# A change to a kernel

A Trainium2 kernel in raw Bass. Each change is traced through the code before it is run; then its result is given, and at the end why.

## The inputs

From the reference program:

~~~python
kernel_name = 'mk_adj_resnorm_d4_adj_r2_8dc669'
~~~

The reference program's inputs, by name, type and shape:

~~~text
x: float32 [32, 256, 256]
adj: float32 [32, 256, 256]
nodemask: bool [32, 256]
L0_gnn_W: float32 [256, 512]
L1_gnn_W1: float32 [256, 256]
L1_gnn_b1: float32 [256]
L1_gnn_W2: float32 [256, 256]
L1_gnn_b2: float32 [256]
L1_gnn_W3: float32 [256, 256]
L1_gnn_b3: float32 [256]
L2_gnn_W_qkv: float32 [256, 1536]
L2_gnn_W_out: float32 [512, 256]
L2_gnn_b_out: float32 [256]
L3_gnn_W_qk: float32 [128, 256]
L3_gnn_W_v: float32 [256, 256]
~~~

## The kernel

This version passes the check below. Parts that the changes do not touch are left out, as marked.

~~~python
from contextlib import ExitStack
import numpy as np
import concourse.bass as bass
from concourse import mybir
F32 = mybir.dt.float32
F32R = mybir.dt.float32r
ALU = mybir.AluOpType
ACT = mybir.ActivationFunctionType
AX = mybir.AxisListType
def graph_blocks_kernel(nc, x_d, adj_d, nodemask, xT_d, adjT_d, w0_d, w123_d, L1_b1, L1_b2, L1_b3, wqkv_d, wout_d,
                        L2_bout, w3_d, out):
    G, N, F = out.shape
    P = 128
    NT = N // P
# ... lines 15 to 25 left out
    HALF = 16
# ... lines 27 to 29 left out
    with ctx:
        def sb(name, shape, dt=F32):
            return ctx.enter_context(nc.sbuf_tensor(name, shape, dt))
        def sem(name):
            return ctx.enter_context(nc.semaphore(name))
        def sems(name, n=2):
            return [sem(f"{name}_{i}") for i in range(n)]
# ... lines 37 to 58 left out
        adj_sb = sb("adj_sb", [P, 2, NT, N])
        xT_sb = sb("xT_sb", [P, 2, FT, N])
        adjT_sb = sb("adjT_sb", [P, 2, NT, N])
        exp_adj = sb("exp_adj", [P, NT, N])
        adj_junk = sb("adj_junk", [P, NT, N])
        deg = sb("deg", [P, NT])
# ... lines 65 to 75 stand in the diff
        x1_b3 = sb("x1_b3", [P, NT, F])
# ... lines 77 to 84 left out
        qkT = [sb(f"qkT_{s}", [P, 2, 2, N + HALF], F32R)[:, :, :, 0:N] for s in "hl"]
        prob = work[:, 0].rearrange("p (a i h j) -> p a i h j", a=2, i=NT, h=2)
        shift = sb("shift", [P, 2, 2, NT])
        psum_exp = sb("psum_exp", [P, 2, 2, NT])
        rsum = sb("rsum", [P, 2, 2, NT])
        probT = work[:, 1].rearrange("p (a h j i) -> p a h j i", a=2, h=2, j=NT)
        sb("space_2", [P, HALF // 2])
# ... lines 92 to 138 left out
        PROBT = ((6, 1), (7, 6), (2, 3), (5, 0))
        PV = (6, 7, 1, 0)
        MASK = 0
        def bank(n):
            return psum[:, n]
        def bank2(n):
            return psum[:, n:n + 2]
        def halves(ap):
            return ap.rearrange("p (a b) -> p a b", a=2)
        dma_w0, dma_w123 = sems("dma_w0"), sems("dma_w123", 3)
        (dma_mask, dma_w3, dma_wqkv, dma_wout, dma_biases) = (
# ... lines 150 to 156 stand in the diff
            sem(n) for n in ("pe_mask", "pe_w0", "pe_w3", "pe_xT", "pe_adjT", "pe_sup0", "pe_self", "pe_agg",
                             "pe_gcn", "pe_x2T", "pe_v", "pe_qk", "pe_scores", "pe_probT", "pe_pv",
# ... lines 159 to 178 stand in the diff
        dve_bn, dve_mv = sems("dve_bn", 4), sems("dve_mv", 4)
        def once(g):
            return min(g + 1, G)
        def nth(g, p):
            return min(PAIRS * g + p + 1, PAIRS * G)
        def nth2(g, p, i):
            return min(2 * (PAIRS * g + p) + i + 1, 2 * PAIRS * G)
        def live(g):
            return 0 <= g < G
        def loaded(g):
            return 16 * (g // 2 + 1)
        def reuse(eng, semaphore, n):
            if n > 0:
                eng.wait_ge(semaphore, n)
# ... lines 193 to 267 left out
        def _(pool):
            nc.gpsimd.memset(one[:, :], 1.0)
            nc.gpsimd.memset(eps[:, :], LN_EPS)
            nc.gpsimd.memset(minus_half[:, :], -0.5).then_inc(pool_const, 1)
            nc.gpsimd.memset(ident[:, :], 0.0).then_inc(pool_ident, 1)
            pool.wait_ge(pool_ident, 1)
            nc.gpsimd.affine_select(out=ident[:, :], in_=ident[:, :], compare_op=ALU.not_equal, fill=1.0,
                                    base=0, pattern=[[-1, P]], channel_multiplier=1).then_inc(pool_ident, 1)
            pool.wait_ge(pool_const, 1)
            def norm_rstd(k, g):
                if not live(g):
                    return
                pool.wait_ge(dve_mv[k], once(g))
                nc.gpsimd.tensor_tensor(mv[:, k, :, 1], mv[:, k, :, 1], eps[:, :], ALU.add) \
                    .then_inc(pool_var[k], 1)
# ... lines 283 to 309 stand in the diff
                norm_rstd(3, G - 2)
                norm_rstd(3, G - 1)
# ... lines 312 to 316 left out
        def _(act):
            def copy(dst, src, scale=1.0):
                return nc.scalar.activation(dst, src, ACT.Copy, scale=scale)
            def weight_hi(dst, src):
                return copy(dst, src).then_inc(act_w, 1)
# ... lines 322 to 338 left out
            def masks():
                act.wait_ge(dma_mask, 16)
                copy(mask_all[:, :], mask_all_u8[:, :]).then_inc(act_mask_fp, 1)
# ... lines 342 to 345 left out
            def x_hi(g):
                if not live(g):
                    return
                act.wait_ge(dma_xT[g % 2], loaded(g))
                copy(fT_of(g)[0][:, :, :], xT_sb[:, g % 2]).then_inc(act_xT, 1)
            def adj_hi(g):
                if not live(g):
                    return
                act.wait_ge(dma_adjT[g % 2], loaded(g))
                copy(adjT[0][:, g % ADJS], adjT_sb[:, g % 2]).then_inc(act_adjT, 1)
            def degrees(g):
                if not live(g):
                    return
                act.wait_ge(dma_adj[g % 2], loaded(g))
                reuse(act, dve_rdeg, once(g - 1))
                for t in range(NT):
                    last = nc.scalar.activation(adj_junk[:, t], adj_sb[:, g % 2, t], ACT.Copy,
                                                accum_out=deg[:, t:t + 1])
                last.then_inc(act_deg, 1)
# ... lines 365 to 373 stand in the diff
                    return
                act.wait_ge(dma_mask_row[g % 2], loaded(g))
                if g == 0:
                    act.wait_ge(act_mask, 1)
                for t in range(NT):
                    last = nc.scalar.activation(minus_big[:, g % 2, t], mask_row[:, g % 2], ACT.Copy,
                                                bias=-BIG, scale=big_col[:, t, g:g + 1])
                last.then_inc(act_minus_big, 1)
            def sup0_hi(g):
# ... lines 383 to 388 left out
                else:
                    reuse(act, pe_gcn, once(g - 1))
                    act.wait_ge(pe_sup0, once(g))
                copy(sup_of(g)[0][:, :, :], halves(bank(SUP0))).then_inc(act_sup0, 1)
            def self_copy(g):
# ... lines 394 to 397 left out
                copy(self_part[:, :, :], halves(bank(SELF))).then_inc(act_self, 1)
            def x1_hi(g):
# ... lines 400 to 402 left out
                copy(fT_of(g)[0][:, :, :], x1[:, :, :]).then_inc(act_x1_hi, 1)
            def sup_hi(layer, g):
# ... lines 405 to 407 left out
                copy(sup_of(g)[0][:, :, :], halves(bank(SUP[layer]))).then_inc(act_sup[layer], 1)
# ... lines 409 to 418 left out
            def hidden_hi(layer, g):
# ... lines 420 to 422 left out
                copy(hidT_of(g)[0][:, :, :], hid_of(g)[:, :, :]).then_inc(act_hid_hi[layer], 1)
            def x2_hi(g):
# ... lines 425 to 427 left out
                copy(x2T[0][:, :, :], halves(bank(X2T))).then_inc(act_x2T, 1)
            def values(g):
# ... lines 430 to 432 left out
                copy(v_sb[:, :, :], bank2(VALUES), scale=MIX).then_inc(act_v, 1)
            def qk_hi(g, p):
                if not live(g):
                    return
                act.wait_ge(pe_qk, nth(g, p))
                if p == 2:
                    act.wait_ge(pe_scores, nth(g, p - 2))
                copy(qkT[0][:, p % 2], halves(bank(QK[p]))).then_inc(act_qk, 1)
            def exps(g, p, i):
                if not live(g):
                    return
                act.wait_ge(dve_scores, nth2(g, p, i))
                for h in range(2):
                    last = nc.scalar.activation(prob[:, p % 2, i, h], prob[:, p % 2, i, h], ACT.Exp,
# ... lines 447 to 457 stand in the diff
                act.wait_ge(pe_pv, nth(g, p))
                copy(oT[0][:, p], bank(PV[p])[:, 0:N]).then_inc(act_oT, 1)
            def x3_hi(g):
# ... lines 461 to 463 left out
                copy(x3T[0][:, :, :], halves(bank(X3T))).then_inc(act_x3T, 1)
            def tail_qkv(g):
# ... lines 466 to 468 left out
                copy(qkv3[:, :, :], bank2(PROJ3)[:, :, 0:L3C]).then_inc(act_qkv3, 1)
            def gate_exps(g):
# ... lines 471 to 473 left out
                nc.scalar.activation(gate_exp[:, :], bank(GATE_ROW)[0:1, 0:N], ACT.Exp, bias=gate_shift[:, :],
                                     scale=-1.0, accum_out=gate_sum[:, :]).then_inc(act_gate_exp, 1)
            def gate_column(g):
                if not live(g):
                    return
# ... lines 479 to 490 stand in the diff
                exps(s - 2, 0, 0)
# ... lines 492 to 495 left out
                qk_hi(s - 2, 2)
# ... lines 497 to 516 stand in the diff
                out_hi(s - 2, 0)
# ... lines 518 to 526 left out
            def first_graphs():
# ... lines 528 to 567 left out
                adj_exp(2)
# ... lines 569 to 578 left out
                hidden(1, 1)
# ... lines 580 to 590 stand in the diff
                exps(0, 3, 0)
                out_hi(0, 0)
                sup_hi(0, 2)
                out_hi(0, 1)
# ... lines 595 to 605 stand in the diff
                out_hi(0, 2)
# ... lines 607 to 613 left out
                adj_exp(3)
# ... lines 615 to 620 left out
                sup_hi(2, 2)
# ... lines 622 to 631 stand in the diff
                x1_hi(3)
# ... lines 633 to 637 left out
                qk_hi(2, 0)
# ... lines 639 to 649 stand in the diff
                out_hi(1, 3)
# ... lines 651 to 661 left out
                adj_exp(4)
                sup_hi(2, 3)
                mask_bias(3)
                sup0_hi(4)
# ... lines 666 to 676 stand in the diff
                x1_hi(4)
# ... lines 678 to 682 left out
                sup_hi(0, 4)
# ... lines 684 to 693 stand in the diff
                exps(G - 1, 0, 1)
                out_hi(G - 2, 3)
                exps(G - 1, 1, 0)
# ... lines 697 to 707 stand in the diff
                exps(G - 1, 3, 0)
                values(G - 1)
                exps(G - 1, 3, 1)
# ... lines 711 to 720 stand in the diff
# ... lines 721 to 731 left out
        def _(dve):
            V_ = nc.vector
            def f32(ap):
                return ap.bitcast(F32)
            def lo(dst, src, hi_part):
                return V_.tensor_tensor(dst, src, f32(hi_part), ALU.subtract)
# ... lines 738 to 760 left out
            def norm_stats(k, g):
# ... lines 762 to 765 left out
                if k == 1:
                    dve.wait_ge(dve_x2_pre, once(g))
# ... lines 768 to 779 left out
            def norm_apply(k, g):
# ... lines 781 to 788 left out
                for t in range(NT):
                    last = V_.tensor_scalar(dst[:, t], src[:, t], mv[:, k, t, 0:1], rstd[:, k, t:t + 1],
                                            ALU.subtract, ALU.mult)
# ... lines 792 to 797 left out
            def adj_lo(g):
# ... lines 799 to 801 left out
                lo(adjT[1][:, g % ADJS], adjT_sb[:, g % 2], adjT[0][:, g % ADJS]).then_inc(dve_adjT, 1)
            def degrees(g):
# ... lines 804 to 806 left out
                V_.tensor_scalar(rdeg[:, :], deg[:, :], DEG_EPS, None, ALU.max).then_inc(dve_deg, 1)
                dve.wait_ge(dve_deg, once(g))
                V_.reciprocal(rdeg[:, :], rdeg[:, :]).then_inc(dve_rdeg, 1)
            def adj_sum(g):
# ... lines 811 to 817 stand in the diff
                    return
# ... lines 819 to 825 stand in the diff
                                                   scalar=mask_col[:, t, g:g + 1], in1=exp_adj[:, t],
                                                   op0=ALU.mult, op1=ALU.mult)
                last.then_inc(dve_extra, 1)
            def sup0_lo(g):
# ... lines 830 to 832 left out
                lo(sup_of(g)[1][:, :, :], halves(bank(SUP0)), sup_of(g)[0][:, :, :]).then_inc(dve_sup0, 1)
            def aggregate(g):
# ... lines 835 to 839 left out
                for t in range(NT):
                    last = V_.scalar_tensor_tensor(out=x1_pre[:, t], in0=bank(AGG)[:, t * F:(t + 1) * F],
                                                   scalar=rdeg[:, t:t + 1], in1=self_part[:, t],
                                                   op0=ALU.mult, op1=ALU.add)
                last.then_inc(dve_agg, 1)
            def relu_residual(g):
                if not live(g):
                    return
                dve.wait_ge(dma_x[g % 2], loaded(g))
                dve.wait_ge(dve_agg, once(g))
                V_.scalar_tensor_tensor(out=x1_pre[:, :, :], in0=x1_pre[:, :, :], scalar=0.0, in1=x_sb[:, g % 2],
                                        op0=ALU.max, op1=ALU.add).then_inc(dve_x1_pre, 1)
            def bias_sum(dst, src, row):
                return V_.tensor_tensor(dst, src, row[:, :].unsqueeze(1).broadcast_to([P, NT, F]), ALU.add)
            def x1_bias(g):
# ... lines 855 to 858 left out
                bias_sum(x1_b3[:, :, :], x1[:, :, :], b3_row).then_inc(dve_x1_b3, 1)
            def x2_bias(g):
                if not live(g):
                    return
                bias_sum(x2_bout[:, g % 2], x2[:, :, :], bout_row).then_inc(dve_x2_bout, 1)
            def x1_lo(g):
                if not live(g):
                    return
                dve.wait_ge(act_x1_hi, once(g))
                lo(fT_of(g)[1][:, :, :], x1[:, :, :], fT_of(g)[0][:, :, :]).then_inc(dve_x1_lo, 1)
            def sup_lo(layer, g):
                if not live(g):
                    return
                dve.wait_ge(act_sup[layer], once(g))
                lo(sup_of(g)[1][:, :, :], halves(bank(SUP[layer])), sup_of(g)[0][:, :, :]).then_inc(dve_sup[layer], 1)
            def hidden_lo(layer, g):
                if not live(g):
                    return
                dve.wait_ge(act_hid_hi[layer], once(g))
                lo(hidT_of(g)[1][:, :, :], hid_of(g)[:, :, :], hidT_of(g)[0][:, :, :]).then_inc(dve_hid[layer], 1)
            def gcn_out(g):
# ... lines 880 to 882 left out
                V_.tensor_tensor(x2_pre[:, :, :], halves(bank(GCN)), x1_b3[:, :, :], ALU.add) \
                    .then_inc(dve_x2_pre, 1)
            def x2_lo(g):
                if not live(g):
                    return
                dve.wait_ge(act_x2T, once(g))
                lo(x2T[1][:, :, :], halves(bank(X2T)), x2T[0][:, :, :]).then_inc(dve_x2T, 1)
            def qk_lo(g, p):
                if not live(g):
                    return
                dve.wait_ge(act_qk, nth(g, p))
                lo(qkT[1][:, p % 2], halves(bank(QK[p])), qkT[0][:, p % 2]).then_inc(dve_qk, 1)
            def scores(g, p, i):
                if not live(g):
                    return
                dve.wait_ge(pe_scores, nth(g, p))
                dve.wait_ge(act_minus_big, once(g))
                for h in range(2):
                    last = V_.tensor_tensor_reduce(
                        out=prob[:, p % 2, i, h], in0=bank(SCORES[p] + h)[:, i * N:(i + 1) * N],
                        in1=minus_big[:, g % 2, i], scale=-QK_SCALE, scalar=3.0e38, op0=ALU.add, op1=ALU.min,
                        accum_out=shift[:, p % 2, h, i:i + 1])
                last.then_inc(dve_scores, 1)
            def recip_sums(g, p):
                if not live(g):
                    return
# ... lines 909 to 924 stand in the diff
                dve.wait_ge(act_oT, nth(g, p))
                lo(oT[1][:, p], bank(PV[p])[:, 0:N], oT[0][:, p]).then_inc(dve_oT, 1)
            def attention_out(g):
# ... lines 928 to 930 left out
                dve.wait_ge(dve_x2_bout, once(g))
                V_.tensor_tensor(x3_pre[:, :, :], halves(bank(Y)), x2_bout[:, g % 2], ALU.add) \
                    .then_inc(dve_x3_pre, 1)
            def x3_lo(g):
                if not live(g):
                    return
                dve.wait_ge(act_x3T, once(g))
                lo(x3T[1][:, :, :], halves(bank(X3T)), x3T[0][:, :, :]).then_inc(dve_x3T, 1)
            def tail_k(g):
                if not live(g):
                    return
                dve.wait_ge(act_qkv3, once(g))
                V_.tensor_copy(k3[:, :, 0], qkv3[:, :, D:2 * D]).then_inc(dve_k3_hi, 1)
# ... lines 944 to 955 left out
            def gate_maximum(g):
# ... lines 957 to 959 left out
                V_.tensor_reduce(gate_shift[:, :], bank(GATE_ROW)[0:1, 0:N], AX.X, ALU.min).then_inc(dve_gate_shift, 1)
            def gate_probs(g):
                if not live(g):
                    return
                dve.wait_ge(act_gate_exp, once(g))
                V_.reciprocal(gate_rsum[:, :], gate_sum[:, :]).then_inc(dve_gate_rsum, 1)
                dve.wait_ge(dve_gate_rsum, once(g))
                V_.tensor_scalar(gate_prob[:, :], gate_exp[:, :], gate_rsum[:, :], None, ALU.mult) \
                    .then_inc(dve_gate_prob, 1)
            def tail_out(g):
# ... lines 970 to 972 left out
                reuse(dve, dve_y, once(g - 1))
                for t in range(NT):
                    last = V_.scalar_tensor_tensor(out=x4_pre[:, t], in0=qkv3[:, t, 2 * D:L3C],
                                                   scalar=gate_col[:, t:t + 1], in1=x3[:, t],
# ... lines 977 to 984 stand in the diff
# ... lines 985 to 988 left out
                sup_lo(1, s - 3)
# ... lines 990 to 1009 stand in the diff
# ... lines 1010 to 1012 left out
# ... lines 1013 to 1021 stand in the diff
# ... lines 1022 to 1026 left out
                x3_lo(s - 5)
# ... lines 1028 to 1047 stand in the diff
                w0_lo(1)
# ... lines 1049 to 1057 left out
                adj_sum(0)
                norm_apply(0, 0)
                w123_lo(0)
                adj_extra(0)
# ... lines 1062 to 1065 left out
                sup_lo(0, 0)
# ... lines 1067 to 1087 left out
                adj_sum(1)
                sup_lo(0, 1)
                x2_lo(0)
                adj_lo(2)
                adj_extra(1)
                w3_lo()
                hidden_lo(0, 1)
# ... lines 1095 to 1103 left out
                sup_lo(1, 1)
# ... lines 1105 to 1112 stand in the diff
                norm_stats(0, 2)
                norm_mean(0, 2)
# ... lines 1115 to 1126 stand in the diff
                scores(0, 3, 0)
                scores(0, 3, 1)
                recip_sums(0, 2)
# ... lines 1130 to 1147 stand in the diff
                out_lo(G - 4, 2)
# ... lines 1149 to 1152 left out
                scores(G - 3, 1, 1)
# ... lines 1154 to 1169 stand in the diff
                norm_stats(2, G - 4)
# ... lines 1171 to 1179 left out
                tail_out(G - 5)
# ... lines 1181 to 1186 stand in the diff
# ... lines 1187 to 1192 left out
                adj_sum(G - 1)
# ... lines 1194 to 1196 left out
                sup_lo(0, G - 1)
# ... lines 1198 to 1213 stand in the diff
                scores(G - 2, 1, 1)
# ... lines 1215 to 1217 left out
                sup_lo(1, G - 1)
# ... lines 1219 to 1226 stand in the diff
                recip_sums(G - 2, 1)
# ... lines 1228 to 1243 stand in the diff
                x2_lo(G - 1)
                scores(G - 2, 3, 0)
                norm_mean(3, G - 4)
                scores(G - 2, 3, 1)
# ... lines 1248 to 1263 stand in the diff
                tail_gate(G - 3)
                scores(G - 1, 1, 0)
                out_lo(G - 2, 2)
                scores(G - 1, 1, 1)
# ... lines 1268 to 1284 stand in the diff
                scores(G - 1, 3, 0)
                scores(G - 1, 3, 1)
# ... lines 1287 to 1301 stand in the diff
                gate_maximum(G - 2)
# ... lines 1303 to 1327 left out
        def _(pe):
# ... lines 1329 to 1402 left out
            def mix(g, part):
                if not live(g):
                    return
                if part == HI:
                    pe.wait_ge(act_x1_hi, once(g))
                    reuse(pe, dve_x2_pre, once(g - 1))
                else:
                    pe.wait_ge(dve_x1_lo, once(g))
# ... lines 1411 to 1463 left out
            def values(g, part):
                if not live(g):
                    return
# ... lines 1467 to 1473 stand in the diff
                        pe.wait_ge(dve_scores, nth2(g, 1, 1))
                else:
                    pe.wait_ge(dve_x2T, once(g))
# ... lines 1477 to 1481 left out
            def qk(g, p):
# ... lines 1483 to 1485 left out
                if (p, g) == (2, 31):
                    reuse(pe, act_qkv3, once(g - 2))
                    pe.wait_ge(dve_x2T, once(g))
                else:
                    pe.wait_ge(dve_x2T, once(g))
                    if p == 1:
                        reuse(pe, dve_oT, nth(g - 1, p - 1))
                    if p == 2:
                        reuse(pe, act_oT, nth(g - 1, p))
                        reuse(pe, dve_oT, nth(g - 1, p))
                    if p == 0:
                        pe.wait_ge(act_x2T, once(g))
# ... lines 1498 to 1501 left out
            def scores(g, p):
                if not live(g):
                    return
                if (p, g) == (0, 0):
                    pe.wait_ge(act_self, once(g + 2))
                    pe.wait_ge(dve_qk, nth(g, 0))
# ... lines 1508 to 1518 stand in the diff
                for n, (left, right) in enumerate(ALL):
# ... lines 1520 to 1526 left out
            def probs_t(g, p, h):
# ... lines 1528 to 1538 stand in the diff
                    if p == 0 and h == 0:
                        pe.wait_ge(act_v, once(g))
                    if p == 3 and h == 1:
                        reuse(pe, act_qkv3, once(g - 1))
                transpose_tiles(bank(PROBT[p][h]), prob[:, p % 2, :, h]).then_inc(pe_probT, 1)
            def attend(g, p):
                if not live(g):
# ... lines 1546 to 1561 stand in the diff
                    for h in range(2):
                        last = mm(bank(PV[p])[h * D:(h + 1) * D, 0:N], v_sb[:, k, (2 * p + h) * D:(2 * p + h + 1) * D],
                                  probT[:, p % 2, h, k], start=k == 0, stop=k == NT - 1)
                last.then_inc(pe_pv, 1)
            def project_out(g, part):
                if not live(g):
                    return
                if part == HI:
                    weights(g, W_OUT)
                    pe.wait_ge(dve_oT, nth(g, 2))
                    pe.wait_ge(dve_oT, nth(g, 1))
                    pe.wait_ge(dve_oT, nth(g, 0))
                else:
                    pe.wait_ge(dve_oT, nth(g, 3))
# ... lines 1576 to 1581 left out
            def x3_transpose(g):
                if not live(g):
                    return
                pe.wait_ge(dve_scores, nth2(g + 1, 2, 1))
                pe.wait_ge(dve_x[2], once(g))
                transpose_tiles(bank(X3T), x3).then_inc(pe_x3T, 1)
            def tail_project(g, part):
                if not live(g):
                    return
                if part == HI:
                    weights(g, W_LAST)
                    pe.wait_ge(act_x3T, once(g))
                    pe.wait_ge(dve_scores, nth2(g + 1, 3, 1))
# ... lines 1595 to 1623 left out
            def gate_column(g):
# ... lines 1625 to 1627 left out
                pe.wait_ge(act_gate_exp, once(g))
                pe.wait_ge(dve_x2_pre, once(g + 3))
# ... lines 1630 to 1885 left out
            pe.wait_ge(pool_ident, 2)
# ... lines 1887 to 1922 left out
~~~

## The check

Each version is built for the chip and then run in the instruction-level simulator with its race detector on. The run must end, and the outputs must be finite and agree with the reference within bounds. A version can fail by a data race, a semaphore race, a deadlock, NaN or inf, wrong values, a read of memory that it has not written, or a refusal by the build. The simulator fills memory that was never written with NaN and refuses most reads of bytes that still belong to an earlier tile.

## Change 1, to the kernel above

~~~diff
--- before.py
+++ after.py
@@ -65,11 +65,11 @@
         rdeg = sb("rdeg", [P, NT])
         extra = sb("extra", [P, 2, NT, N])
         minus_big = sb("minus_big", [P, 2, NT, N])
+        sb("space_0", [P, HALF])
         adjT = [sb(f"adjT_{s}", [P, ADJS, NT, N], F32R) for s in "hl"]
+        sb("space_1", [P, HALF])
         fT = [sb(f"fT_{s}", [P, FT, N], F32R) for s in "hl"]
-        sb("space_0", [P, HALF])
         sup = [sb(f"sup_{s}", [P, NT, F], F32R) for s in "hl"]
-        sb("space_1", [P, HALF])
         self_part = sb("self_part", [P, NT, F])
         x1_pre = sb("x1_pre", [P, NT, F])
         x1 = sb("x1", [P, NT, F])
@@ -150,7 +150,7 @@
             sem(n) for n in ("dma_mask", "dma_w3", "dma_wqkv", "dma_wout", "dma_biases"))
         dma_x, dma_adj, dma_mask_row, dma_out = (sems(n) for n in ("dma_x", "dma_adj", "dma_mask_row", "dma_out"))
         dma_xT, dma_adjT = sems("dma_xT"), sems("dma_adjT")
-        pool_const, pool_ident = sem("pool_const"), sem("pool_ident")
+        pool_const, pool_ident, pool_prob = sem("pool_const"), sem("pool_ident"), sem("pool_prob")
         pool_var, pool_rstd = sems("pool_var", 4), sems("pool_rstd", 4)
         (pe_mask, pe_w0, pe_w3, pe_xT, pe_adjT, pe_sup0, pe_self, pe_agg, pe_gcn, pe_x2T, pe_v,
          pe_qk, pe_scores, pe_probT, pe_pv, pe_y, pe_x3T, pe_proj3, pe_adjk, pe_gate_row, pe_gate_col) = (
@@ -159,20 +159,20 @@
                              "pe_y", "pe_x3T", "pe_proj3", "pe_adjk", "pe_gate_row", "pe_gate_col"))
         pe_sup, pe_hid = sems("pe_sup", 3), sems("pe_hid")
         (act_w, act_mask, act_mask_fp, act_xT, act_adjT, act_deg, act_exp_adj, act_minus_big, act_sup0, act_self,
-         act_x1_hi, act_x2T, act_v, act_qk, act_exp, act_probT, act_oT, act_x3T, act_qkv3, act_gate_exp,
+         act_x1_hi, act_x2T, act_v, act_qk, act_exp, act_oT, act_x3T, act_qkv3, act_gate_exp,
          act_gate_col) = (
             sem(n) for n in ("act_w", "act_mask", "act_mask_fp", "act_xT", "act_adjT", "act_deg", "act_exp_adj",
                              "act_minus_big", "act_sup0", "act_self", "act_x1_hi", "act_x2T", "act_v", "act_qk",
-                             "act_exp", "act_probT", "act_oT", "act_x3T", "act_qkv3", "act_gate_exp",
+                             "act_exp", "act_oT", "act_x3T", "act_qkv3", "act_gate_exp",
                              "act_gate_col"))
         act_sup, act_hid, act_hid_hi = sems("act_sup", 3), sems("act_hid"), sems("act_hid_hi")
         (dve_w, dve_xT, dve_adjT, dve_deg, dve_rdeg, dve_adj_sum, dve_extra, dve_sup0, dve_agg, dve_x1_pre,
-         dve_x1_b3, dve_x1_lo, dve_x2_pre, dve_x2_bout, dve_x2T, dve_qk, dve_scores, dve_rsum, dve_prob, dve_oT,
+         dve_x1_b3, dve_x1_lo, dve_x2_pre, dve_x2_bout, dve_x2T, dve_qk, dve_scores, dve_rsum, dve_probT, dve_oT,
          dve_x3_pre, dve_x3T, dve_k3_hi, dve_k3, dve_gate,
          dve_gate_shift, dve_gate_rsum, dve_gate_prob, dve_x4_pre, dve_y) = (
             sem(n) for n in ("dve_w", "dve_xT", "dve_adjT", "dve_deg", "dve_rdeg", "dve_adj_sum", "dve_extra",
                              "dve_sup0", "dve_agg", "dve_x1_pre", "dve_x1_b3", "dve_x1_lo", "dve_x2_pre",
-                             "dve_x2_bout", "dve_x2T", "dve_qk", "dve_scores", "dve_rsum", "dve_prob", "dve_oT",
+                             "dve_x2_bout", "dve_x2T", "dve_qk", "dve_scores", "dve_rsum", "dve_probT", "dve_oT",
                              "dve_x3_pre", "dve_x3T", "dve_k3_hi", "dve_k3", "dve_gate", "dve_gate_shift",
                              "dve_gate_rsum", "dve_gate_prob", "dve_x4_pre", "dve_y"))
         dve_sup, dve_hid, dve_x = sems("dve_sup", 3), sems("dve_hid"), sems("dve_x", 3)
@@ -283,27 +283,56 @@
                 pool.wait_ge(pool_var[k], once(g))
                 nc.gpsimd.tensor_tensor(rstd[:, k], mv[:, k, :, 1], minus_half[:, :], ALU.pow) \
                     .then_inc(pool_rstd[k], 1)
+            def probs(g, p):
+                if not live(g):
+                    return
+                pool.wait_ge(dve_rsum, nth(g, p))
+                for h in range(2):
+                    for i in range(NT):
+                        last = nc.gpsimd.tensor_scalar(prob[:, p % 2, i, h], prob[:, p % 2, i, h],
+                                                       rsum[:, p % 2, h, i:i + 1], None, ALU.mult)
+                    last.then_inc(pool_prob, 1)
             def slot(s):
                 norm_rstd(3, s - 4)
+                probs(s - 1, 0)
+                probs(s - 1, 1)
                 norm_rstd(1, s)
                 norm_rstd(2, s - 2)
                 norm_rstd(0, s + 1)
+                probs(s - 1, 2)
+                probs(s - 1, 3)
             def first_graphs():
                 norm_rstd(0, 0)
                 norm_rstd(0, 1)
                 norm_rstd(1, 0)
+                probs(0, 0)
+                probs(0, 1)
                 norm_rstd(0, 2)
                 norm_rstd(1, 1)
+                probs(0, 2)
+                probs(0, 3)
+                probs(1, 0)
+                probs(1, 1)
                 norm_rstd(1, 2)
                 norm_rstd(2, 0)
                 norm_rstd(0, 3)
+                probs(1, 2)
+                probs(1, 3)
+                probs(2, 0)
+                probs(2, 1)
+                norm_rstd(1, 3)
                 norm_rstd(2, 1)
-                norm_rstd(1, 3)
                 norm_rstd(0, 4)
+                probs(2, 2)
+                probs(2, 3)
                 norm_rstd(3, 0)
+                probs(3, 0)
+                probs(3, 1)
                 norm_rstd(1, 4)
                 norm_rstd(2, 2)
                 norm_rstd(0, 5)
+                probs(3, 2)
+                probs(3, 3)
             def last_graphs():
                 norm_rstd(3, G - 3)
                 norm_rstd(2, G - 1)
@@ -365,9 +394,9 @@
             def adj_exp(g):
                 if not live(g):
                     return
-                act.wait_ge(dma_adj[g % 2], loaded(g))
+                act.wait_ge(dma_adjT[g % 2], loaded(g))
                 reuse(act, dve_extra, once(g - 1))
-                nc.scalar.activation(exp_adj[:, :, :], adj_sb[:, g % 2], ACT.Exp, scale=-1.0) \
+                nc.scalar.activation(exp_adj[:, :, :], adjT_sb[:, g % 2], ACT.Exp, scale=-1.0) \
                     .then_inc(act_exp_adj, 1)
             def mask_bias(g):
                 if not live(g):
@@ -447,11 +476,6 @@
                                                 bias=shift[:, p % 2, h, i:i + 1], scale=-1.0,
                                                 accum_out=psum_exp[:, p % 2, h, i:i + 1])
                 last.then_inc(act_exp, 1)
-            def probs_t(g, p, h):
-                if not live(g):
-                    return
-                act.wait_ge(pe_probT, nth2(g, p, h))
-                copy(probT[:, p % 2, h], halves(bank(PROBT[p][h]))).then_inc(act_probT, 1)
             def out_hi(g, p):
                 if not live(g):
                     return
@@ -479,12 +503,8 @@
                 act.wait_ge(pe_gate_col, once(g))
                 copy(gate_col[:, :], bank(GATE_COL)[:, 0:NT]).then_inc(act_gate_col, 1)
             def slot(s):
-                probs_t(s - 3, 2, 0)
-                probs_t(s - 3, 2, 1)
                 hidden(0, s - 1)
                 hidden_hi(0, s - 1)
-                probs_t(s - 3, 3, 0)
-                probs_t(s - 3, 3, 1)
                 out_hi(s - 3, 2)
                 x_hi(s)
                 degrees(s)
@@ -497,20 +517,16 @@
                 exps(s - 2, 1, 0)
                 hidden(1, s - 1)
                 hidden_hi(1, s - 1)
-                adj_exp(s)
                 exps(s - 2, 1, 1)
                 mask_bias(s - 1)
                 adj_hi(s)
                 sup_hi(2, s - 1)
                 sup0_hi(s)
                 values(s - 2)
+                adj_exp(s)
                 self_copy(s)
                 qk_hi(s - 2, 3)
                 gate_column(s - 4)
-                probs_t(s - 2, 0, 0)
-                probs_t(s - 2, 0, 1)
-                probs_t(s - 2, 1, 0)
-                probs_t(s - 2, 1, 1)
                 x2_hi(s - 1)
                 exps(s - 2, 2, 0)
                 exps(s - 2, 2, 1)
@@ -580,11 +596,7 @@
                 hidden_hi(1, 1)
                 sup_hi(2, 1)
                 values(0)
-                probs_t(0, 0, 0)
                 x1_hi(2)
-                probs_t(0, 0, 1)
-                probs_t(0, 1, 0)
-                probs_t(0, 1, 1)
                 exps(0, 2, 0)
                 exps(0, 2, 1)
                 x2_hi(1)
@@ -595,11 +607,7 @@
                 exps(0, 3, 1)
                 qk_hi(1, 0)
                 qk_hi(1, 1)
-                probs_t(0, 2, 0)
-                probs_t(0, 2, 1)
-                probs_t(0, 3, 0)
                 hidden(0, 2)
-                probs_t(0, 3, 1)
                 hidden_hi(0, 2)
                 mask_bias(2)
                 adj_hi(3)
@@ -622,10 +630,6 @@
                 sup0_hi(3)
                 values(1)
                 qk_hi(1, 3)
-                probs_t(1, 0, 0)
-                probs_t(1, 0, 1)
-                probs_t(1, 1, 0)
-                probs_t(1, 1, 1)
                 exps(1, 2, 0)
                 x2_hi(2)
                 x3_hi(0)
@@ -639,11 +643,7 @@
                 tail_qkv(0)
                 sup_hi(0, 3)
                 qk_hi(2, 1)
-                probs_t(1, 2, 0)
-                probs_t(1, 2, 1)
-                probs_t(1, 3, 0)
                 hidden(0, 3)
-                probs_t(1, 3, 1)
                 x_hi(4)
                 hidden_hi(0, 3)
                 out_hi(1, 2)
@@ -666,11 +666,7 @@
                 values(2)
                 qk_hi(2, 3)
                 gate_column(0)
-                probs_t(2, 0, 0)
-                probs_t(2, 0, 1)
                 x2_hi(3)
-                probs_t(2, 1, 0)
-                probs_t(2, 1, 1)
                 exps(2, 2, 0)
                 exps(2, 2, 1)
                 x3_hi(1)
@@ -684,10 +680,6 @@
                 tail_qkv(1)
                 qk_hi(3, 1)
             def last_graphs():
-                probs_t(G - 2, 2, 0)
-                probs_t(G - 2, 2, 1)
-                probs_t(G - 2, 3, 0)
-                probs_t(G - 2, 3, 1)
                 qk_hi(G - 1, 2)
                 exps(G - 1, 0, 0)
                 out_hi(G - 2, 2)
@@ -697,11 +689,7 @@
                 exps(G - 1, 1, 1)
                 gate_exps(G - 3)
                 qk_hi(G - 1, 3)
-                probs_t(G - 1, 0, 0)
                 gate_column(G - 3)
-                probs_t(G - 1, 0, 1)
-                probs_t(G - 1, 1, 0)
-                probs_t(G - 1, 1, 1)
                 exps(G - 1, 2, 0)
                 exps(G - 1, 2, 1)
                 x3_hi(G - 2)
@@ -711,10 +699,6 @@
                 tail_qkv(G - 2)
                 out_hi(G - 1, 0)
                 out_hi(G - 1, 1)
-                probs_t(G - 1, 2, 0)
-                probs_t(G - 1, 2, 1)
-                probs_t(G - 1, 3, 0)
-                probs_t(G - 1, 3, 1)
                 out_hi(G - 1, 2)
                 out_hi(G - 1, 3)
                 gate_exps(G - 2)
@@ -811,7 +795,7 @@
                 if not live(g):
                     return
                 dve.wait_ge(act_exp_adj, once(g))
-                V_.tensor_tensor(exp_adj[:, :, :], exp_adj[:, :, :], adj_sb[:, g % 2], ALU.add) \
+                V_.tensor_tensor(exp_adj[:, :, :], exp_adj[:, :, :], adjT_sb[:, g % 2], ALU.add) \
                     .then_inc(dve_adj_sum, 1)
             def adj_extra(g):
                 if not live(g):
@@ -819,7 +803,7 @@
                 if g == 0:
                     dve.wait_ge(act_mask, 1)
                 dve.wait_ge(dma_mask_row[g % 2], loaded(g))
-                reuse(dve, dve_prob, nth2(g - 2, 3, 1))
+                reuse(dve, dve_probT, nth2(g - 2, 3, 1))
                 dve.wait_ge(dve_adj_sum, once(g))
                 for t in range(NT):
                     last = V_.scalar_tensor_tensor(out=extra[:, g % 2, t], in0=mask_row[:, g % 2],
@@ -909,16 +893,14 @@
                 dve.wait_ge(act_exp, nth2(g, p, 1))
                 dve.wait_ge(act_exp, nth2(g, p, 0))
                 V_.reciprocal(rsum[:, p % 2], psum_exp[:, p % 2]).then_inc(dve_rsum, 1)
-            def probs(g, p, h):
-                if not live(g):
-                    return
-                if h == 0:
-                    dve.wait_ge(dve_rsum, nth(g, p))
-                for i in range(NT):
-                    last = V_.scalar_tensor_tensor(out=prob[:, p % 2, i, h], in0=prob[:, p % 2, i, h],
-                                                   scalar=rsum[:, p % 2, h, i:i + 1], in1=extra[:, g % 2, i],
-                                                   op0=ALU.mult, op1=ALU.add)
-                last.then_inc(dve_prob, 1)
+            def probs_t(g, p, h):
+                if not live(g):
+                    return
+                dve.wait_ge(pe_probT, nth2(g, p, h))
+                if p == 0 and h == 0:
+                    dve.wait_ge(dve_extra, once(g))
+                V_.tensor_tensor(probT[:, p % 2, h], halves(bank(PROBT[p][h])), extra[:, g % 2], ALU.add) \
+                    .then_inc(dve_probT, 1)
             def out_lo(g, p):
                 if not live(g):
                     return
@@ -977,8 +959,12 @@
                                                    op0=ALU.mult, op1=ALU.add)
                 last.then_inc(dve_x4_pre, 1)
             def slot(s):
+                probs_t(s - 5, 2, 0)
+                probs_t(s - 5, 2, 1)
+                probs_t(s - 5, 3, 0)
+                probs_t(s - 5, 3, 1)
+                hidden_lo(0, s - 3)
                 scores(s - 4, 0, 0)
-                hidden_lo(0, s - 3)
                 scores(s - 4, 0, 1)
                 out_lo(s - 5, 2)
                 gate_maximum(s - 6)
@@ -990,20 +976,16 @@
                 x_lo(s - 2)
                 scores(s - 4, 1, 1)
                 recip_sums(s - 4, 0)
+                adj_extra(s - 3)
                 qk_lo(s - 4, 2)
-                probs(s - 4, 0, 0)
-                probs(s - 4, 0, 1)
                 degrees(s - 2)
                 hidden_lo(1, s - 3)
-                adj_sum(s - 2)
                 recip_sums(s - 4, 1)
                 norm_apply(3, s - 7)
-                probs(s - 4, 1, 0)
                 attention_out(s - 5)
                 adj_lo(s - 2)
                 sup_lo(2, s - 3)
                 norm_stats(2, s - 5)
-                probs(s - 4, 1, 1)
                 gcn_out(s - 3)
                 sup0_lo(s - 2)
                 norm_mean(2, s - 5)
@@ -1013,9 +995,13 @@
                 relu_residual(s - 2)
                 norm_apply(1, s - 3)
                 qk_lo(s - 4, 3)
+                probs_t(s - 4, 0, 0)
+                probs_t(s - 4, 0, 1)
                 tail_out(s - 6)
+                probs_t(s - 4, 1, 0)
                 norm_stats(0, s - 2)
                 norm_mean(0, s - 2)
+                probs_t(s - 4, 1, 1)
                 norm_apply(2, s - 5)
                 scores(s - 4, 2, 0)
                 scores(s - 4, 2, 1)
@@ -1028,20 +1014,16 @@
                 out_lo(s - 4, 0)
                 recip_sums(s - 4, 2)
                 x1_lo(s - 2)
-                probs(s - 4, 2, 0)
                 qk_lo(s - 3, 0)
-                probs(s - 4, 2, 1)
                 recip_sums(s - 4, 3)
+                adj_sum(s - 2)
+                sup_lo(0, s - 2)
                 tail_k(s - 5)
-                sup_lo(0, s - 2)
                 out_lo(s - 4, 1)
                 norm_mean(3, s - 6)
-                probs(s - 4, 3, 0)
-                probs(s - 4, 3, 1)
                 x2_bias(s - 3)
                 qk_lo(s - 3, 1)
                 tail_gate(s - 5)
-                adj_extra(s - 2)
             def first_graphs():
                 x_lo(0)
                 w0_lo(0)
@@ -1105,8 +1087,6 @@
                 relu_residual(2)
                 recip_sums(0, 0)
                 recip_sums(0, 1)
-                probs(0, 0, 0)
-                probs(0, 0, 1)
                 qk_lo(0, 2)
                 x2_bias(0)
                 hidden_lo(1, 1)
@@ -1115,12 +1095,14 @@
                 qk_lo(0, 3)
                 sup_lo(2, 1)
                 norm_apply(0, 2)
-                probs(0, 1, 0)
-                probs(0, 1, 1)
                 gcn_out(1)
                 norm_stats(1, 1)
                 x1_lo(2)
                 norm_mean(1, 1)
+                probs_t(0, 0, 0)
+                probs_t(0, 0, 1)
+                probs_t(0, 1, 0)
+                probs_t(0, 1, 1)
                 scores(0, 2, 0)
                 scores(0, 2, 1)
                 norm_apply(1, 1)
@@ -1130,18 +1112,17 @@
                 x2_lo(1)
                 x2_bias(1)
                 out_lo(0, 0)
-                probs(0, 2, 0)
                 sup_lo(0, 2)
-                probs(0, 2, 1)
                 recip_sums(0, 3)
                 qk_lo(1, 0)
-                probs(0, 3, 0)
-                probs(0, 3, 1)
                 adj_sum(2)
                 qk_lo(1, 1)
                 out_lo(0, 1)
-                adj_extra(2)
             def last_graphs():
+                probs_t(G - 4, 2, 0)
+                probs_t(G - 4, 2, 1)
+                probs_t(G - 4, 3, 0)
+                probs_t(G - 4, 3, 1)
                 scores(G - 3, 0, 0)
                 norm_apply(3, G - 6)
                 hidden_lo(0, G - 2)
@@ -1154,16 +1135,13 @@
                 x_lo(G - 1)
                 sup_lo(1, G - 2)
                 recip_sums(G - 3, 0)
+                adj_extra(G - 2)
                 x1_bias(G - 2)
-                probs(G - 3, 0, 0)
                 hidden_lo(1, G - 2)
                 degrees(G - 1)
                 qk_lo(G - 3, 2)
                 recip_sums(G - 3, 1)
                 gate_probs(G - 5)
-                probs(G - 3, 0, 1)
-                probs(G - 3, 1, 0)
-                probs(G - 3, 1, 1)
                 adj_lo(G - 1)
                 attention_out(G - 4)
                 sup_lo(2, G - 2)
@@ -1181,6 +1159,10 @@
                 qk_lo(G - 3, 3)
                 norm_apply(2, G - 4)
                 norm_mean(0, G - 1)
+                probs_t(G - 3, 0, 0)
+                probs_t(G - 3, 0, 1)
+                probs_t(G - 3, 1, 0)
+                probs_t(G - 3, 1, 1)
                 scores(G - 3, 2, 0)
                 scores(G - 3, 2, 1)
                 norm_apply(0, G - 1)
@@ -1198,16 +1180,16 @@
                 recip_sums(G - 3, 2)
                 recip_sums(G - 3, 3)
                 tail_k(G - 4)
-                probs(G - 3, 2, 0)
-                probs(G - 3, 2, 1)
-                probs(G - 3, 3, 0)
-                probs(G - 3, 3, 1)
                 norm_mean(3, G - 5)
                 out_lo(G - 3, 1)
                 qk_lo(G - 2, 1)
                 x1_bias(G - 1)
                 tail_gate(G - 4)
                 hidden_lo(0, G - 1)
+                probs_t(G - 3, 2, 0)
+                probs_t(G - 3, 2, 1)
+                probs_t(G - 3, 3, 0)
+                probs_t(G - 3, 3, 1)
                 scores(G - 2, 0, 0)
                 scores(G - 2, 0, 1)
                 scores(G - 2, 1, 0)
@@ -1219,8 +1201,6 @@
                 recip_sums(G - 2, 0)
                 adj_extra(G - 1)
                 out_lo(G - 3, 3)
-                probs(G - 2, 0, 0)
-                probs(G - 2, 0, 1)
                 qk_lo(G - 2, 2)
                 norm_apply(3, G - 5)
                 hidden_lo(1, G - 1)
@@ -1228,16 +1208,18 @@
                 attention_out(G - 3)
                 norm_stats(2, G - 3)
                 sup_lo(2, G - 1)
-                probs(G - 2, 1, 0)
                 norm_mean(2, G - 3)
                 gcn_out(G - 1)
-                probs(G - 2, 1, 1)
                 norm_stats(1, G - 1)
                 norm_mean(1, G - 1)
                 qk_lo(G - 2, 3)
                 tail_out(G - 4)
                 norm_apply(1, G - 1)
                 norm_stats(3, G - 4)
+                probs_t(G - 2, 0, 0)
+                probs_t(G - 2, 0, 1)
+                probs_t(G - 2, 1, 0)
+                probs_t(G - 2, 1, 1)
                 scores(G - 2, 2, 0)
                 norm_apply(2, G - 3)
                 scores(G - 2, 2, 1)
@@ -1248,16 +1230,16 @@
                 x3_lo(G - 3)
                 recip_sums(G - 2, 2)
                 out_lo(G - 2, 0)
-                probs(G - 2, 2, 0)
-                probs(G - 2, 2, 1)
                 recip_sums(G - 2, 3)
-                probs(G - 2, 3, 0)
-                probs(G - 2, 3, 1)
                 qk_lo(G - 1, 0)
                 qk_lo(G - 1, 1)
                 out_lo(G - 2, 1)
                 tail_k(G - 3)
                 norm_apply(3, G - 4)
+                probs_t(G - 2, 2, 0)
+                probs_t(G - 2, 2, 1)
+                probs_t(G - 2, 3, 0)
+                probs_t(G - 2, 3, 1)
                 scores(G - 1, 0, 0)
                 qk_lo(G - 1, 2)
                 scores(G - 1, 0, 1)
@@ -1268,17 +1250,17 @@
                 recip_sums(G - 1, 0)
                 gate_maximum(G - 3)
                 out_lo(G - 2, 3)
-                probs(G - 1, 0, 0)
-                probs(G - 1, 0, 1)
                 recip_sums(G - 1, 1)
                 attention_out(G - 2)
                 gate_probs(G - 3)
-                probs(G - 1, 1, 0)
-                probs(G - 1, 1, 1)
                 qk_lo(G - 1, 3)
                 norm_stats(2, G - 2)
                 tail_out(G - 3)
                 norm_mean(2, G - 2)
+                probs_t(G - 1, 0, 0)
+                probs_t(G - 1, 0, 1)
+                probs_t(G - 1, 1, 0)
+                probs_t(G - 1, 1, 1)
                 scores(G - 1, 2, 0)
                 scores(G - 1, 2, 1)
                 norm_apply(2, G - 2)
@@ -1287,15 +1269,15 @@
                 recip_sums(G - 1, 2)
                 x3_lo(G - 2)
                 norm_stats(3, G - 3)
-                probs(G - 1, 2, 0)
-                probs(G - 1, 2, 1)
                 recip_sums(G - 1, 3)
                 norm_mean(3, G - 3)
-                probs(G - 1, 3, 0)
-                probs(G - 1, 3, 1)
                 tail_k(G - 2)
                 out_lo(G - 1, 0)
                 out_lo(G - 1, 1)
+                probs_t(G - 1, 2, 0)
+                probs_t(G - 1, 2, 1)
+                probs_t(G - 1, 3, 0)
+                probs_t(G - 1, 3, 1)
                 tail_gate(G - 2)
                 out_lo(G - 1, 2)
                 out_lo(G - 1, 3)
@@ -1467,7 +1449,7 @@
                 if part == HI:
                     weights(g, W_QKV + 1)
                     if g == 31:
-                        pe.wait_ge(act_probT, nth2(g, 1, 1))
+                        pe.wait_ge(dve_probT, nth2(g, 1, 1))
                         pe.wait_ge(act_x2T, once(g))
                     else:
                         pe.wait_ge(act_x2T, once(g))
@@ -1508,11 +1490,11 @@
                 else:
                     pe.wait_ge(dve_qk, nth(g, p))
                     if p == 0:
-                        reuse(pe, act_probT, nth2(g - 1, p + 2, 1))
+                        reuse(pe, dve_probT, nth2(g - 1, p + 2, 1))
                     if p == 1:
                         reuse(pe, dve_oT, nth(g - 1, p))
                     if p == 3:
-                        pe.wait_ge(act_probT, nth2(g, p - 3, 1))
+                        pe.wait_ge(dve_probT, nth2(g, p - 3, 1))
                     if p == 2:
                         reuse(pe, act_gate_col, once(g - 2))
                         pe.wait_ge(dve_x2_pre, once(g + 1))
@@ -1528,11 +1510,11 @@
                 if not live(g):
                     return
                 if (p, h, g) == (0, 0, 31):
-                    pe.wait_ge(dve_prob, nth2(g, 0, 0))
+                    pe.wait_ge(pool_prob, nth2(g, 0, 0))
                 else:
-                    pe.wait_ge(dve_prob, nth2(g, p, h))
+                    pe.wait_ge(pool_prob, nth2(g, p, h))
                     if p == 1 and h == 1:
-                        pe.wait_ge(act_probT, nth2(g, p - 1, 0))
+                        pe.wait_ge(dve_probT, nth2(g, p - 1, 0))
                     if p == 2 and h == 1:
                         pe.wait_ge(act_qk, nth(g + 1, p - 2))
                         pe.wait_ge(dve_qk, nth(g + 1, p - 2))
@@ -1546,16 +1528,16 @@
                     return
                 if (p, g) == (2, 30):
                     pe.wait_ge(act_qk, nth(g + 1, 2))
-                    pe.wait_ge(act_probT, nth2(g, 2, 1))
-                    pe.wait_ge(act_probT, nth2(g, 2, 0))
+                    pe.wait_ge(dve_probT, nth2(g, 2, 1))
+                    pe.wait_ge(dve_probT, nth2(g, 2, 0))
                     pe.wait_ge(dve_qk, nth(g + 1, 2))
                     pe.wait_ge(act_v, once(g))
                 else:
-                    pe.wait_ge(act_probT, nth2(g, p, 1))
-                    pe.wait_ge(act_probT, nth2(g, p, 0))
+                    pe.wait_ge(dve_probT, nth2(g, p, 1))
+                    pe.wait_ge(dve_probT, nth2(g, p, 0))
                     pe.wait_ge(act_v, once(g))
                     if p == 0:
-                        pe.wait_ge(act_probT, nth2(g, p + 1, 1))
+                        pe.wait_ge(dve_probT, nth2(g, p + 1, 1))
                     if p == 2:
                         pe.wait_ge(act_hid[0], once(g + 2))
                 for k in range(NT):
~~~

### Trace

1. The hunks, in order.
- Allocation: two pads, `space_0` and `space_1`, of `[P, HALF]` move to either side of `adjT`.
- Semaphores: `pool_prob` is added, `act_probT` is dropped, and `dve_prob` becomes `dve_probT`.
- Pool: new `probs(g, p)` scales `prob` by `rsum` in place. Calls enter `slot` and `first_graphs`, and `norm_rstd(1, 3)` and `norm_rstd(2, 1)` swap.
- ACT: `adj_exp` reads `adjT_sb` under `dma_adjT`, `probs_t` is removed, and `adj_exp(s)` moves behind `values(s - 2)`.
- DVE: `adj_sum` adds `adjT_sb`. `probs` is replaced by `probs_t`, which reads PROBT banks, adds `extra` and writes `probT`. `adj_extra` and `adj_sum` move.
- PE: waits on `act_probT` become `dve_probT`, and waits on `dve_prob` become `pool_prob`.

2. Space and semaphores. The same two pads exist under the same names, so the byte total is unchanged. One semaphore is added and one removed.

3. Mathematics. Before, the transposed quantity was `prob*rsum + extra`, with extra[i,j] = row[j]·col[i]·(adj + exp(-adj))[i,j]. Now `extra` is added after the transpose, so it must be indexed [j,i]. `adj_exp` and `adj_sum` both read `adjT_sb`, giving (adjT + exp(-adjT))[j,i], and the factor row[i]·col[j] is the same product. Row block t is matched with the key block on both sides. `probT[:, p % 2, h]` is [P, NT, N], as are `halves(bank(...))` and `extra[:, g % 2]`. Values agree.

4. Operand legality. Pool `tensor_scalar` touches `prob` and `rsum`, both SBUF, so the rule that GpSimd has no PSUM port (the Trainium skill, "PSUM — Partial Sum Buffer") is kept. DVE `probs_t` has one PSUM input and one SBUF input, within the limit of one PSUM tensor input. Both start at partition 0.

5. Pool counts. `last.then_inc(pool_prob, 1)` sits inside the h loop, two per pair, each after the NT writes of that h. PE waits `nth2(g, p, h)`: (0,0,0) is 1 and (0,3,1) is 8. Pool order is pairs 0 to 3, so counts match. Could an increment arrive before its first i write is done? The two i instructions cover the same partitions on the same cores, and each core takes its share in order. The Pool reads the results of `exps` only through `dve_rsum`, which follows both `act_exp` waits.

6. Does `rsum[:, p % 2]` get overwritten while Pool reads it? For g middle, `recip_sums(g, 2)` follows `scores(g, 2, *)`, which follows `probs_t(g, 0, 1)` in the DVE list. That one waited `pe_probT`, which followed `pool_prob`. For the next graph, `probs_t(s - 5, 3, 1)` is at the slot top, before `scores(s - 4, 0, 0)`. The tail lists keep this: `probs_t(G - 2, 3, 1)` precedes `scores(G - 1, 0, 0)`. The same chain protects `prob` from the new scores. Closed.

7. `probT[:, p % 2, h]` must not be overwritten before `attend` of the pair two earlier. ACT once covered this through `out_hi`. On DVE, `out_lo(s - 4, 0)` and `out_lo(s - 4, 1)` wait `act_oT`, hence `pe_pv`, and stand in the slot before `probs_t(g, 2, 0)`. In the tail, `out_lo(G - 3, 1)` precedes `probs_t(G - 3, 2, 0)`, and `out_lo(G - 2, 3)` precedes `probs_t(G - 1, 0, 0)`. Closed where printed; the slot's `out_lo(s - 5, 3)` is on an unprinted line.

8. `extra`, two slots. `adj_extra(g)` waits `dve_probT` for (g-2, 3, 1). g=0 gives -8 and g=1 gives 0, both skipped; g=2 gives 8. In slot 5, `probs_t(0, 3, 1)` heads the list and `adj_extra(2)` comes later, so the wait can be met. `probs_t(g, 0, 0)` waits `dve_extra` of g: slot 6 needs 3, and slot 5 reached 3 with `adj_extra(2)`. The last, `adj_extra(G - 1)`, follows `probs_t(G - 3, 3, 1)`. No self-deadlock.

9. `exp_adj`, one buffer. `adj_exp(s)` waits `dve_extra` of s-1, made in DVE slot s+2 after `recip_sums(s - 2, 0)`, which needs `exps(s - 2, 0, *)`. These precede `adj_exp(s)` on ACT in the slot. In `first_graphs`, `adj_exp(3)` now needs `adj_extra(2)` in slot 5, behind `recip_sums(1, 0)`, hence behind `exps(1, 0, 1)` on ACT. Is that before `adj_exp(3)`? The seven lines between `out_hi(0, 2)` and `adj_exp(3)` are left out. The slot has this order, but the preamble cannot be settled.

10. Pool order against DVE. Slot s' of DVE pairs with Pool slot s'-3. `probs(s - 1, 0)` and `probs(s - 1, 1)` need `recip_sums` 0 and 1, which precede the DVE applications of norms 1, 2 and 0. `probs` 2 and 3 come after `norm_rstd(0, s + 1)`. In the preamble, `probs(1, 0)` and `(1, 1)` precede `norm_rstd(1, 2)`. DVE slot 5 issues both reciprocals before `norm_apply(1, 2)`. `norm_rstd(3, 0)` follows `probs(2, 3)`, and its first consumer `norm_apply(3, 0)` is in slot 7. No cycle.

11. PSUM banks. PROBT is (6,1), (7,6), (2,3), (5,0). Bank 6 is reused at (1,1) with a wait on `dve_probT` (g,0,0). `attend(g, 0)` writes bank 6 after waiting (g,1,1). `scores(g, 3)` waits (g,0,1), and `scores(g, 0)` waits (g-1,2,1). `values` for ordinary g waits `dve_scores` (g,1,1), which on DVE follows `probs_t(g-1, 3, 1)`. Could another PE write have leaned on a later ACT copy to cover the old ACT `probs_t`? Some PE lines are left out; the printed hand-offs all name the new reader.

12. `adjT_sb`. First read is safe: `adj_exp` waits `dma_adjT`, and `adj_sum` waits `act_exp_adj` behind it. The reload is the question. `adj_lo(s - 2)` increments `dve_adjT` mid-slot, while `adj_sum(s - 2)` reads the same half near the slot end. A reload guarded by `dve_adjT` alone could overwrite it. If the `adj` reload, which had to be held behind `dve_adj_sum`, is issued earlier on the same queue, its sequencer wait also covers `adjT`. The Trainium skill ("DMA: Bandwidth & Descriptors") says semaphore waits are made on the issuing sequencer before dispatch, so this cover would be real. The loading lines are left out and unchanged; the printed code decides neither way.

13. PE deadlock. `probs_t(g, 2, 1)` waits `dve_qk` of (g+1, 0). `qk_lo(s - 3, 0)` lies in the slot before DVE waits on that transpose. `attend(g, 2)` waits `act_hid[0]` of g+2, made on ACT with no DVE `probs_t(g, 2)` in front of it. `scores(g, 2)` waits `dve_x2_pre` of g+1, and `gcn_out(s - 3)` precedes the DVE need. Nothing printed closes a cycle.

14. Weighing. All printed hand-offs count correctly, and the transposed `extra` is consistent. The riskiest new access is the `adj_sum` read of `adjT_sb`; its first use is closed by `dve.wait_ge(act_exp_adj, once(g))`, but its reload guard is unprinted, so a data race remains the main alternative. A preamble deadlock through `adj_exp(3)` comes next. No fault follows from the printed lines, so a pass is the forecast.

Verdict before the run: it passes the check (chance of passing: 70 in 100).

### Result

The version passed the check. It also gave the right result on a Trainium2 chip.

## Why change 1 passed

A near version deadlocked:

~~~text
DeadlockException: Deadlock detected!
simulate(): machine quiescent with 53 timeline(s) still parked — deadlock:
  core 0 I-105: parked on SemWait { wait: SyncWait { sync_type: semaphore, id: 192, ant_name: Some("dve_extra"), wait_mode: sem_ge_imm, wait_value: Some(3), wait_reg: None }, receive_overhead_ns: 0 }
  core 0 I-10993: parked on SemWait { wait: SyncWait { sync_type: semaphore, id: 204, ant_name: Some("dve_probT"), wait_mode: sem_ge_imm, wait_value: Some(6), wait_reg: None }, receive_overhead_ns: 29 }
[cut]
~~~

From that version to this one:

~~~diff
--- before.py
+++ after.py
@@ -518,5 +518,4 @@
                 hidden(1, s - 1)
                 hidden_hi(1, s - 1)
-                adj_exp(s)
                 exps(s - 2, 1, 1)
                 mask_bias(s - 1)
@@ -525,4 +524,5 @@
                 sup0_hi(s)
                 values(s - 2)
+                adj_exp(s)
                 self_copy(s)
                 qk_hi(s - 2, 3)
@@ -977,8 +977,8 @@
                 scores(s - 4, 1, 1)
                 recip_sums(s - 4, 0)
+                adj_extra(s - 3)
                 qk_lo(s - 4, 2)
                 degrees(s - 2)
                 hidden_lo(1, s - 3)
-                adj_sum(s - 2)
                 recip_sums(s - 4, 1)
                 norm_apply(3, s - 7)
@@ -1017,5 +1017,5 @@
                 qk_lo(s - 3, 0)
                 recip_sums(s - 4, 3)
-                adj_extra(s - 2)
+                adj_sum(s - 2)
                 sup_lo(0, s - 2)
                 tail_k(s - 5)
@@ -1119,5 +1119,4 @@
                 qk_lo(1, 1)
                 out_lo(0, 1)
-                adj_extra(2)
             def last_graphs():
                 probs_t(G - 4, 2, 0)
@@ -1137,4 +1136,5 @@
                 sup_lo(1, G - 2)
                 recip_sums(G - 3, 0)
+                adj_extra(G - 2)
                 x1_bias(G - 2)
                 hidden_lo(1, G - 2)
~~~

The easiest place to break was the wait in `adj_extra`: `reuse(dve, dve_probT, nth2(g - 2, 3, 1))`. In this version DVE itself makes those increments. The rule, read from the code, is that a queue taken in order cannot wait for an increment that only its own later instruction makes.

For g = 2 the wait is for 2·3 + 1 + 1 = 8. DVE `first_graphs` issues only four `probs_t` calls for graph 0, so it ends with `dve_probT` at 4. The other four head slot 5 as `probs_t(s - 5, 2, 0)` to `probs_t(s - 5, 3, 1)`. `adj_extra(s - 3)` stands after them, so its wait can be met. `probs_t(2, 0, 0)` needs `dve_extra` at 3 only in slot 6.

The near version kept `adj_extra(2)` at the end of `first_graphs`, ahead of those four calls, so DVE would wait for 8 while holding 4. The message fits. The wait on `dve_probT` for 6 matches two PE waits in the printed code, `attend(0, 2)` and `scores(1, 0)`, since both ask for `nth2(0, 2, 1)`. The wait on `dve_extra` for 3 has the value that `adj_exp(3)` asks for, but the message names no engine, and a wait in the unprinted loading lines could ask for the same value. Either way, `dve_extra` reaches 3 only with `adj_extra(2)`. The printed part of the message does not show DVE's own wait. Moving `adj_extra` back by one graph removes the cycle. Whether moving `adj_exp` was needed as well was not run.

The trace in hindsight. The forecast was right. Step 8 decided it: it computed -8, 0 and 8, and placed `adj_extra(2)` behind the slot 5 `probs_t` calls, exactly the order the near version lacked. Step 7 left one `out_lo` on an unprinted line, step 9 left the preamble order before `adj_exp(3)` open, step 11 noted PE lines left out, and step 12 left the reload guard of `adjT_sb` open. The simulator pass settles these doubts for the simulated run: no deadlock and no reported race. The correct result on the chip is one observation and does not show which unprinted wait guards the reload.

To carry over. When a consumer moves onto the engine that also waits for its completion count, compute the first positive wait value and check that enough of that engine's own increments stand earlier in its queue, above all where a preamble hands over to the steady slots.
